# A change to a kernel

A Trainium2 kernel in raw Bass. Each change is traced through the code before it is run; then its result is given, and at the end why.

## The inputs

From the reference program:

~~~python
kernel_name = 'mk_dlrm_tower_d1_rec_r8_49f18b'
~~~

The reference program's inputs, by name, type and shape:

~~~text
r_dense_features: float32 [2048, 128]
ids: int32 [2048, 26]
tbl_0: float32 [125000, 128]
tbl_1: float32 [12500, 128]
tbl_2: float32 [1250, 128]
tbl_3: float32 [1250, 128]
tbl_4: float32 [1250, 128]
tbl_5: float32 [1000, 128]
tbl_6: float32 [1000, 128]
tbl_7: float32 [12500, 128]
tbl_8: float32 [12500, 128]
tbl_9: float32 [1250, 128]
tbl_10: float32 [12500, 128]
tbl_11: float32 [1250, 128]
tbl_12: float32 [1000, 128]
tbl_13: float32 [12500, 128]
tbl_14: float32 [1000, 128]
tbl_15: float32 [12500, 128]
tbl_16: float32 [12500, 128]
tbl_17: float32 [1250, 128]
tbl_18: float32 [12500, 128]
tbl_19: float32 [1250, 128]
tbl_20: float32 [1000, 128]
tbl_21: float32 [1000, 128]
tbl_22: float32 [1250, 128]
tbl_23: float32 [1000, 128]
tbl_24: float32 [1250, 128]
tbl_25: float32 [1250, 128]
W_top1: float32 [607, 512]
b_top1: float32 [512]
W_top2: float32 [512, 256]
b_top2: float32 [256]
W_top3: float32 [256, 1]
~~~

## The kernel

This version passes the check below.

~~~python
import concourse.bass as bass
from concourse import mybir
from contextlib import ExitStack
P = 128
def rectangles(n):
    room = -(-n * (n - 1) // 2 // P) * P
    for rows in range(n, 0, -1):
        found, j1, at = [], n, 0
        while j1 > 1:
            for r in range(min(rows, j1 - 1), 0, -1):
                rest = (j1 - r) * (j1 - r - 1) // 2
                left, step = j1 - r - 1, max(r - 1, 1)
                least = (left // step) * step * (step - 1) // 2
                if at + r * (j1 - 1) + rest + least <= room:
                    break
            found.append((j1 - r, j1, at))
            at += r * (j1 - 1)
            j1 -= r
        if at <= room:
            return found, room
    raise ValueError(n)
def chunk_rows(n_rows):
    return max(r for r in range(1, P + 1) if n_rows % r == 0)
def dlrm_tower(nc, cold_ids, hot_ids, dense, cold, hot, w_dense, w_pairs, b1, w2, b2, w3, out):
    fp32, fp32r, int32 = mybir.dt.float32, mybir.dt.float32r, mybir.dt.int32
    ACT, ALU = mybir.ActivationFunctionType, mybir.AluOpType
    B, D = dense.shape
    HOT = len(hot)
    N = 1 + len(cold) + HOT
    NC = 1 + len(cold)
    H1, H2 = w2.shape[1] * P, w2.shape[2]
    M1, M2 = H1 // P, H2 // P
    TILES = B // P
    SIDES = 2
    STEPS = TILES // SIDES
    SB = SIDES * P
    RECTANGLES, PLACES = rectangles(N)
    C = PLACES // P
    Q = 4
    GROUPS = [range(q, min(q + Q, NC)) for q in range(0, NC, Q)]
    S = 32
    R = chunk_rows(hot[0].shape[0])
    CH = [t.shape[0] // R for t in hot]
    assert all(t.shape[0] % R == 0 for t in hot)
    NSTAGE = 3
    OH = 3
    PER_VISIT = 512 // SB
    LOTS = [range(h, min(h + PER_VISIT, HOT)) for h in range(0, HOT, PER_VISIT)]
    NT = 3
    LATE = len(GROUPS) - 2
    VISITS = [("T", side, q) for side in range(SIDES) for q in range(len(GROUPS))] \
        + [("hot", 0, m) for m in range(len(LOTS))]
    per_step = [len(range(k, len(VISITS), NT)) for k in range(NT)]
    before_loop = [0] * NT
    for n in range(len(VISITS) - len(LOTS), len(VISITS)):
        before_loop[n % NT] += 1
    def visit(i, what, side, q):
        n = VISITS.index((what, side, q))
        return n % NT, i * per_step[n % NT] + (before_loop[n % NT] + n // NT)
    def filled(i, side, q):
        n = VISITS.index(("T", side, q))
        return n % NT, i * len(range(n % NT, SIDES * len(GROUPS), NT)) + (n // NT + 1)
    def on_scalar(side, q):
        return side == 1 or q % 2 == 0
    BOTH, FIRST, SECOND = slice(0, SB), slice(0, P), slice(P, SB)
    ctx = ExitStack()
    with ctx:
        def sb(name, shape, dt=fp32):
            return ctx.enter_context(nc.sbuf_tensor(name, shape, dt))
        def pb(name):
            return ctx.enter_context(nc.psum_tensor(name, [P, 512], fp32))
        def sem(name):
            return ctx.enter_context(nc.semaphore(name))
        idx = [sb(f"idx{s}", [P, NC - 1], int32) for s in range(SIDES)]
        rows = [sb(f"rows{s}", [P, NC, D]) for s in range(SIDES)]
        featT = [sb(f"featT{s}", [P, P * N + S]) for s in range(SIDES)]
        square = sb("square", [P, N - 1, S])
        pairs = sb("pairs", [P, PLACES])
        pairsT = [sb(f"pairsT_{x}", [P, C, SB], fp32r) for x in ("high", "low")]
        denseT = [sb(f"denseT_{x}", [P, SB], fp32r) for x in ("high", "low")]
        hid1 = sb("hid1", [P, M1, SB])
        hid2 = sb("hid2", [P, M2, SB])
        y_row = sb("y_row", [1, B])
        ident = sb("ident", [P, P])
        row_no_int = sb("row_no_int", [P, max(CH)], int32)
        row_no = sb("row_no", [P, max(CH)])
        ids_wide = sb("ids_wide", [P, HOT, SB], int32)
        onehot = [sb(f"onehot{o}", [P, max(CH), SB], fp32r) for o in range(OH)]
        table = [[sb(f"table{h}_{x}", [P, CH[h], D], fp32r) for x in ("high", "low")] for h in range(HOT)]
        wd = [sb(f"wd_{x}", [P, H1], fp32r) for x in ("high", "low")]
        wp = [sb(f"wp_{x}", [P, C, H1], fp32r) for x in ("high", "low")]
        STAGE = max(2 * H1, max(CH) * D)
        stage = [sb(f"stage{s}", [P, STAGE]) for s in range(NSTAGE)]
        wd_sum = sb("wd_sum", [P, H1])
        w2s = sb("w2s", [P, M1, H2])
        w3s = sb("w3s", [P, M2])
        b1s = sb("b1s", [P, M1])
        b2s = sb("b2s", [P, M2])
        bankT = [pb(f"bankT{k}") for k in range(NT)]
        gram = ctx.enter_context(nc.psum_tensor("gram", [P, S, S], fp32))
        bankZ = pb("bankZ")
        bankH = [pb(f"bankH{k}") for k in range(2)]
        idx_loaded = [sem(f"idx_loaded{s}") for s in range(SIDES)]
        gathers_begun = sem("gathers_begun")
        dense_loaded = [sem(f"dense_loaded{s}") for s in range(SIDES)]
        rows_loaded = [[sem(f"rows_loaded{s}_{q}") for q in range(len(GROUPS))] for s in range(SIDES)]
        rows_used = [sem(f"rows_used{s}") for s in range(SIDES)]
        bankT_full = [sem(f"bankT_full{k}") for k in range(NT)]
        bankT_free = [sem(f"bankT_free{k}") for k in range(NT)]
        ident_zero = sem("ident_zero")
        ident_ready = sem("ident_ready")
        row_no_counted = sem("row_no_counted")
        row_no_ready = sem("row_no_ready")
        slack_ready = sem("slack_ready")
        small_loaded = sem("small_loaded")
        staged = [sem(f"staged{s}") for s in range(NSTAGE)]
        wd_summed = sem("wd_summed")
        high_ready = sem("high_ready")
        split_ready = sem("split_ready")
        ids_wide_loaded = sem("ids_wide_loaded")
        onehot_ready = sem("onehot_ready")
        onehot_used = sem("onehot_used")
        gram_full = sem("gram_full")
        square_ready = sem("square_ready")
        pairs_ready = sem("pairs_ready")
        bankZ_full = sem("bankZ_full")
        pairsT_high_ready = sem("pairsT_high_ready")
        pairsT_ready = sem("pairsT_ready")
        dense_high_ready = sem("dense_high_ready")
        denseT_ready = sem("denseT_ready")
        bankH_full = [sem(f"bankH_full{k}") for k in range(2)]
        hid1_ready = sem("hid1_ready")
        hid2_ready = sem("hid2_ready")
        y_taken = sem("y_taken")
        y_stored = sem("y_stored")
        ids_t = cold_ids.rearrange("(t p) f -> t p f", p=P)
        dense_t = dense.rearrange("(t p) d -> t p d", p=P)
        def staged_view(n, parts, width):
            return stage[n % NSTAGE][0:parts, 0:width]
        SPLITS = []
        for h in range(HOT):
            SPLITS.append((hot[h].rearrange("(c p) d -> p c d", p=R),
                           staged_view(len(SPLITS), R, CH[h] * D).rearrange("p (c d) -> p c d", d=D),
                           [table[h][x][0:R, :, :] for x in range(2)]))
        TABLES_SPLIT = len(SPLITS)
        for c in range(0, C, 2):
            m = min(2, C - c)
            SPLITS.append((w_pairs[:, c:c + m, :],
                           staged_view(len(SPLITS), P, m * H1).rearrange("p (c h) -> p c h", h=H1),
                           [wp[x][:, c:c + m, :] for x in range(2)]))
        DENSE_STAGE = len(SPLITS)
        dense_parts = stage[DENSE_STAGE % NSTAGE][:, 0:2 * H1].rearrange("p (a h) -> p a h", a=2)
        block = ctx.enter_context(nc.Block())
        def by_sample(side):
            return featT[side][:, 0:P * N].rearrange("p (b n) -> p b n", n=N)
        def wait(eng, semaphore, value):
            if not isinstance(value, int) or value > 0:
                eng.wait_ge(semaphore, value)
        @block.sync
        def _(sp):
            def load_tile(i, side):
                t = i * SIDES + side
                sp.dma_start(idx[side][:, :], ids_t[bass.ds(t, 1), :, :].rearrange("a p f -> p (a f)"))\
                  .then_inc(idx_loaded[side], 16)
                sp.dma_start(rows[side][:, 0, :], dense_t[bass.ds(t, 1), :, :].rearrange("a p d -> p (a d)"))\
                  .then_inc(dense_loaded[side], 16)
            def load_ids_wide(i):
                sp.dma_start(ids_wide[:, :, :], hot_ids[:, bass.ds(i * SB, SB)].partition_broadcast(P))\
                  .then_inc(ids_wide_loaded, 16)
            load_tile(0, 0)
            load_ids_wide(0)
            for n in range(DENSE_STAGE + 1):
                wait(sp, split_ready, n - NSTAGE + 1)
                view, src = (SPLITS[n][1], SPLITS[n][0]) if n < DENSE_STAGE else (dense_parts, w_dense)
                sp.dma_start(view, src).then_inc(staged[n % NSTAGE], 16)
                if n == NSTAGE - 1:
                    load_tile(0, 1)
            with sp.Fori(0, STEPS - 1) as i:
                sp.wait_ge(onehot_ready, (i + 1) * HOT)
                load_ids_wide(i + 1)
                for side in range(SIDES):
                    sp.wait_ge(rows_used[side], i + 1)
                    load_tile(i + 1, side)
            sp.wait_ge(y_taken, STEPS + 2)
            sp.dma_start(out.rearrange("b a -> a b"), y_row[:, :]).then_inc(y_stored, 16)
            sp.wait_ge(y_stored, 16)
        @block.gpsimd
        def _(pool):
            nc.gpsimd.memset(ident[:, :], 0.0).then_inc(ident_zero, 1)
            nc.gpsimd.iota(row_no_int[:, :], [[R, max(CH)]], base=0, channel_multiplier=1).then_inc(row_no_counted, 1)
            pool.wait_ge(ident_zero, 1)
            nc.gpsimd.affine_select(out=ident[:, :], in_=ident[:, :], compare_op=ALU.not_equal, fill=1.0,
                                    base=0, pattern=[[-1, P]], channel_multiplier=1).then_inc(ident_ready, 1)
            with pool.Fori(0, STEPS) as i:
                for side in range(SIDES):
                    pool.wait_ge(idx_loaded[side], i * 16 + 16)
                    nc.gpsimd.sem_inc(gathers_begun, 1)
                    for q, group in enumerate(GROUPS):
                        for slot in group:
                            if slot:
                                f = slot - 1
                                nc.gpsimd.indirect_dma_start(
                                    rows[side][:, slot, :], None, cold[f][:, :],
                                    bass.IndirectOffsetOnAxis(ap=idx[side][:, f:f + 1], axis=0),
                                ).then_inc(rows_loaded[side][q], 16)
        @block.tensor
        def _(pe):
            def hot_rows(i, m):
                k, before = visit(i, "hot", 0, m)
                wait(pe, bankT_free[k], before)
                for h in LOTS[m]:
                    pe.wait_ge(onehot_ready, (i + 1) * HOT + (h + 1))
                    o = bankT[k][:, (h - LOTS[m][0]) * SB:(h - LOTS[m][0] + 1) * SB]
                    hot1 = onehot[h % OH]
                    for c in range(CH[h]):
                        for x in range(2):
                            last = nc.tensor.matmul(o, table[h][x][0:R, c, :], hot1[0:R, c, :],
                                                    start=c == x == 0, stop=c == CH[h] - 1 and x == 1)
                    last.then_inc(onehot_used, 1)
            def transpose_group(i, side, q):
                k, before = visit(i, "T", side, q)
                gathered = len([slot for slot in GROUPS[q] if slot])
                pe.wait_ge(rows_loaded[side][q], i * (16 * gathered) + 16 * gathered)
                if q == 0:
                    pe.wait_ge(dense_loaded[side], i * 16 + 16)
                wait(pe, bankT_free[k], before)
                for n, slot in enumerate(GROUPS[q]):
                    last = nc.tensor.transpose(bankT[k][:, n * P:(n + 1) * P], rows[side][:, slot, :], ident[:, :])
                last.then_inc(bankT_full[k], 1)
            def products(i, side):
                upto = VISITS.index(("T", side, len(GROUPS) - 1))
                for k in range(NT):
                    pe.wait_ge(bankT_free[k], i * per_step[k] + (before_loop[k] + len(range(k, upto + 1, NT))))
                x = featT[side]
                for g in range(S):
                    for a in range(P // S):
                        at = (a * S + g) * N
                        last = nc.tensor.matmul(gram[a * S:(a + 1) * S, g, 0:N - 1], x[:, at:at + S],
                                                x[:, at + 1:at + N], start=True, stop=True)
                        if g == a == 0:
                            last.then_inc(rows_used[side], 1)
                last.then_inc(gram_full, 1)
            def transpose_pairs(i, side):
                pe.wait_ge(pairs_ready, i * SIDES + (side + 1))
                if side:
                    pe.wait_ge(pairsT_ready, i * SIDES + side)
                for c in range(C):
                    last = nc.tensor.transpose(bankZ[:, c * P:(c + 1) * P], pairs[:, c * P:(c + 1) * P], ident[:, :])
                last.then_inc(bankZ_full, 1)
            def layer1(n, cols, half):
                if half:
                    pe.wait_ge(y_taken, n + 1)
                for m in (2 * half, 2 * half + 1):
                    w, wide = slice(m * P, (m + 1) * P), cols.stop - cols.start
                    o = bankH[half][:, (m % 2) * wide:(m % 2 + 1) * wide]
                    blocks = [([wd[x][:, w] for x in range(2)], [denseT[x][:, cols] for x in range(2)])]
                    blocks += [([wp[x][:, c, w] for x in range(2)], [pairsT[x][:, c, cols] for x in range(2)])
                               for c in range(C)]
                    for b, (weight, value) in enumerate(blocks):
                        nc.tensor.matmul(o, weight[0], value[0], start=b == 0, stop=False)
                        nc.tensor.matmul(o, weight[0], value[1], start=False, stop=False)
                        last = nc.tensor.matmul(o, weight[1], value[0], start=False, stop=b == C)
                last.then_inc(bankH_full[half], 1)
            def layer2(n, cols):
                pe.wait_ge(hid1_ready, n * 2 + 2)
                wide = cols.stop - cols.start
                for m in range(M2):
                    for c in range(M1):
                        last = nc.tensor.matmul(bankH[0][:, m * wide:(m + 1) * wide], w2s[:, c, m * P:(m + 1) * P],
                                                hid1[:, c, cols], start=c == 0, stop=c == M1 - 1)
                last.then_inc(bankH_full[0], 1)
            def layer3(n, cols):
                pe.wait_ge(hid2_ready, n + 1)
                for c in range(M2):
                    last = nc.tensor.matmul(bankH[1][0:1, 0:cols.stop - cols.start], w3s[:, c:c + 1],
                                            hid2[:, c, cols], start=c == 0, stop=c == M2 - 1)
                last.then_inc(bankH_full[1], 1)
            def network(n, cols):
                layer1(n, cols, 0)
                layer1(n, cols, 1)
                layer2(n, cols)
                layer3(n, cols)
            def step(i, first=False, last=False):
                def second_tile(groups):
                    for q in groups:
                        transpose_group(i, 1, q)
                for q in range(len(GROUPS)):
                    transpose_group(i, 0, q)
                if not first:
                    pe.wait_ge(pairsT_ready, i * SIDES)
                    pe.wait_ge(denseT_ready, i * SIDES)
                    layer1(i - 1, BOTH, 0)
                    layer1(i - 1, BOTH, 1)
                products(i, 0)
                if not last:
                    second_tile(range(len(GROUPS)))
                    transpose_pairs(i, 0)
                if not first:
                    layer2(i - 1, BOTH)
                if last:
                    transpose_pairs(i, 0)
                    layer3(i - 1, BOTH)
                    second_tile(range(LATE))
                    pe.wait_ge(pairsT_ready, i * SIDES + 1)
                    pe.wait_ge(denseT_ready, i * SIDES + 1)
                    network(i, FIRST)
                    second_tile(range(LATE, len(GROUPS)))
                products(i, 1)
                if last:
                    transpose_pairs(i, 1)
                    return
                if not first:
                    layer3(i - 1, BOTH)
                for m in range(len(LOTS)):
                    if m == 2:
                        transpose_pairs(i, 1)
                    hot_rows(i, m)
            for side in range(SIDES):
                pe.wait_ge(slack_ready, side + 1)
            for m in range(len(LOTS)):
                hot_rows(-1, m)
            pe.wait_ge(ident_ready, 1)
            pe.wait_ge(split_ready, len(SPLITS) + 1)
            pe.wait_ge(small_loaded, 4 * 16)
            step(0, first=True)
            with pe.Fori(1, STEPS - 1) as i:
                step(i)
            step(STEPS - 1, last=True)
            pe.wait_ge(pairsT_ready, STEPS * SIDES)
            pe.wait_ge(denseT_ready, STEPS * SIDES)
            network(STEPS, SECOND)
        def copy_group(i, eng, copy, side, q):
            k, count = filled(i, side, q)
            eng.wait_ge(bankT_full[k], count)
            group = GROUPS[q]
            src = bankT[k][:, 0:len(group) * P].rearrange("p (n b) -> p n b", b=P)
            dst = by_sample(side)[:, :, group[0]:group[-1] + 1].rearrange("p b n -> p n b")
            copy(dst, src).then_inc(bankT_free[k], 1)
        @block.scalar
        def _(act):
            nc.scalar.sem_inc(y_taken, 1)
            for dst, src in ((w2s[:, :, :], w2), (w3s[:, :], w3), (b1s[:, :], b1), (b2s[:, :], b2)):
                act.dma_start(dst, src).then_inc(small_loaded, 16)
            def high(n, source, part):
                act.wait_ge(staged[n % NSTAGE], (n // NSTAGE + 1) * 16)
                nc.scalar.copy(part, source).then_inc(high_ready, 1)
            def copy_hot(i, m):
                k, _ = visit(i, "hot", 0, m)
                act.wait_ge(onehot_used, (i + 1) * HOT + (LOTS[m][-1] + 1))
                lot, first = LOTS[m], NC + LOTS[m][0]
                src = bankT[k][:, 0:len(lot) * SB].rearrange("p (n s b) -> p n s b", s=SIDES, b=P)
                for side in range(SIDES):
                    last = nc.scalar.copy(by_sample(side)[:, :, first:first + len(lot)].rearrange("p b n -> p n b"),
                                          src[:, :, side, :])
                last.then_inc(bankT_free[k], 1)
            def pairs_high(i, side):
                act.wait_ge(bankZ_full, i * SIDES + (side + 1))
                nc.scalar.copy(pairsT[0][:, :, side * P:(side + 1) * P],
                               bankZ[:, 0:C * P].rearrange("p (c b) -> p c b", b=P)).then_inc(pairsT_high_ready, 1)
            def hidden1(n, cols):
                wide = cols.stop - cols.start
                for half in range(2):
                    act.wait_ge(bankH_full[half], n * 2 + 1)
                    for m in (2 * half, 2 * half + 1):
                        last = nc.scalar.activation(hid1[:, m, cols], bankH[half][:, (m % 2) * wide:(m % 2 + 1) * wide],
                                                    ACT.Relu, bias=b1s[:, m:m + 1])
                    last.then_inc(hid1_ready, 1)
            def hidden2(n, cols):
                wide = cols.stop - cols.start
                act.wait_ge(bankH_full[0], n * 2 + 2)
                for m in range(M2):
                    last = nc.scalar.activation(hid2[:, m, cols], bankH[0][:, m * wide:(m + 1) * wide],
                                                ACT.Relu, bias=b2s[:, m:m + 1])
                last.then_inc(hid2_ready, 1)
            def result(n, start, wide):
                act.wait_ge(bankH_full[1], n * 2 + 2)
                nc.scalar.copy(y_row[:, bass.ds(start, wide)], bankH[1][0:1, 0:wide]).then_inc(y_taken, 1)
            def step(i, first=False, last=False):
                def copy_groups(side, groups):
                    for q in groups:
                        if on_scalar(side, q):
                            copy_group(i, act, nc.scalar.copy, side, q)
                copy_groups(0, range(len(GROUPS)))
                if not first:
                    hidden1(i - 1, BOTH)
                if not last:
                    copy_groups(1, range(len(GROUPS)))
                    pairs_high(i, 0)
                if not first:
                    hidden2(i - 1, BOTH)
                if last:
                    pairs_high(i, 0)
                    result(i - 1, (i - 1) * SB, SB)
                    copy_groups(1, range(LATE))
                    hidden1(i, FIRST)
                    hidden2(i, FIRST)
                    result(i, i * SB, P)
                    copy_groups(1, range(LATE, len(GROUPS)))
                    pairs_high(i, 1)
                    return
                if not first:
                    result(i - 1, (i - 1) * SB, SB)
                for m in range(len(LOTS)):
                    if m == 2:
                        pairs_high(i, 1)
                    copy_hot(i, m)
            for n, (_, view, parts) in enumerate(SPLITS[:TABLES_SPLIT]):
                high(n, view, parts[0])
            for n, (_, view, parts) in enumerate(SPLITS[TABLES_SPLIT:], TABLES_SPLIT):
                high(n, view, parts[0])
            act.wait_ge(wd_summed, 1)
            nc.scalar.copy(wd[0][:, :], wd_sum[:, :]).then_inc(high_ready, 1)
            for m in range(len(LOTS)):
                copy_hot(-1, m)
            act.wait_ge(small_loaded, 4 * 16)
            step(0, first=True)
            with act.Fori(1, STEPS - 1) as i:
                step(i)
            step(STEPS - 1, last=True)
            hidden1(STEPS, SECOND)
            hidden2(STEPS, SECOND)
            result(STEPS, STEPS * SB - P, P)
        @block.vector
        def _(dve):
            def low(n, source, parts):
                dve.wait_ge(high_ready, n + 1)
                nc.vector.tensor_tensor(parts[1], source, parts[0].bitcast(fp32), ALU.subtract)\
                  .then_inc(split_ready, 1)
            def onehots(i, h):
                if h == 0:
                    dve.wait_ge(ids_wide_loaded, i * 16 + 32)
                wait(dve, onehot_used, (i + 1) * HOT + (h - OH + 1))
                for c in range(CH[h]):
                    last = nc.vector.tensor_scalar(onehot[h % OH][0:R, c, :], ids_wide[0:R, h, :],
                                                   row_no[0:R, c:c + 1], None, ALU.is_equal)
                last.then_inc(onehot_ready, 1)
            def dense_parts_of(i, side):
                k, before = visit(i, "T", side, 0)
                dve.wait_ge(bankT_free[k], before + 1)
                source, mine = by_sample(side)[:, :, 0], slice(side * P, (side + 1) * P)
                nc.vector.tensor_copy(denseT[0][:, mine], source).then_inc(dense_high_ready, 1)
                dve.wait_ge(dense_high_ready, i * SIDES + (side + 1))
                nc.vector.tensor_tensor(denseT[1][:, mine], source, denseT[0][:, mine].bitcast(fp32),
                                        ALU.subtract).then_inc(denseT_ready, 1)
            def triangle(i, side):
                dve.wait_ge(gram_full, i * SIDES + (side + 1))
                nc.vector.transpose(square[:, :, :], gram[:, :, 0:N - 1].rearrange("p g j -> p j g"))\
                  .then_inc(square_ready, 1)
                dve.wait_ge(square_ready, i * SIDES + (side + 1))
                for j0, j1, at in RECTANGLES:
                    width = j1 - 1
                    last = nc.vector.tensor_copy(
                        pairs[:, at:at + (j1 - j0) * width].rearrange("p (j i) -> p j i", i=width),
                        square[:, j0 - 1:j1 - 1, 0:width])
                last.then_inc(pairs_ready, 1)
            def pairs_low(i, side):
                dve.wait_ge(pairsT_high_ready, i * SIDES + (side + 1))
                mine = slice(side * P, (side + 1) * P)
                nc.vector.tensor_tensor(pairsT[1][:, :, mine], bankZ[:, 0:C * P].rearrange("p (c b) -> p c b", b=P),
                                        pairsT[0][:, :, mine].bitcast(fp32), ALU.subtract).then_inc(pairsT_ready, 1)
            def step(i, last=False):
                def make(*which):
                    if not last:
                        for h in which:
                            onehots(i, h)
                for side in range(SIDES):
                    for q in range(len(GROUPS)):
                        if not on_scalar(side, q):
                            copy_group(i, dve, nc.vector.tensor_copy, side, q)
                    if side == 0:
                        make(*range(OH))
                        triangle(i, 0)
                        pairs_low(i, 0)
                        dense_parts_of(i, 0)
                dense_parts_of(i, 1)
                triangle(i, 1)
                make(*range(OH, HOT))
                pairs_low(i, 1)
            for side in range(SIDES):
                nc.vector.memset(featT[side][:, P * N:P * N + S], 0.0).then_inc(slack_ready, 1)
            dve.wait_ge(row_no_counted, 1)
            nc.vector.tensor_copy(row_no[:, :], row_no_int[:, :]).then_inc(row_no_ready, 1)
            dve.wait_ge(row_no_ready, 1)
            for h in range(HOT):
                _, view, parts = SPLITS[h]
                low(h, view, parts)
                dve.wait_ge(split_ready, h + 1)
                onehots(-1, h)
            for n, (_, view, parts) in enumerate(SPLITS[TABLES_SPLIT:], TABLES_SPLIT):
                low(n, view, parts)
            dve.wait_ge(staged[DENSE_STAGE % NSTAGE], (DENSE_STAGE // NSTAGE + 1) * 16)
            nc.vector.tensor_tensor(wd_sum[:, :], dense_parts[:, 0, :], dense_parts[:, 1, :], ALU.add)\
              .then_inc(wd_summed, 1)
            low(DENSE_STAGE, wd_sum[:, :], [wd[x][:, :] for x in range(2)])
            with dve.Fori(0, STEPS - 1) as i:
                step(i)
            step(STEPS - 1, last=True)
N_TABLES = 26
N_HOT = 7
def kernel(**inputs):
    import numpy as _np
    import concourse.bacc as _bacc
    from concourse import mybir as _mybir
    from concourse.bass_utils import run_bass_kernel_spmd as _run
    dense, ids = _np.asarray(inputs["r_dense_features"]), _np.asarray(inputs["ids"])
    tables = [_np.asarray(inputs[f"tbl_{f}"]) for f in range(N_TABLES)]
    w1, w2, w3 = (_np.asarray(inputs[n]) for n in ("W_top1", "W_top2", "W_top3"))
    d, n, h1, h2 = dense.shape[1], N_TABLES + 1, w1.shape[1], w2.shape[1]
    by_size = sorted(range(N_TABLES), key=lambda f: len(tables[f]))
    hot, cold = sorted(by_size[:N_HOT]), sorted(by_size[N_HOT:])
    feature = [0] + [1 + f for f in cold + hot]
    found, places = rectangles(n)
    w_pairs = _np.zeros((places, h1), w1.dtype)
    row = {}
    for i in range(n):
        for j in range(i + 1, n):
            row[i, j] = d + len(row)
    for j0, j1, at in found:
        for j in range(j0, j1):
            for i in range(j):
                pair = tuple(sorted((feature[i], feature[j])))
                w_pairs[at + (j - j0) * (j1 - 1) + i] = w1[row[pair]]
    w_pairs = w_pairs.reshape(-1, P, h1).transpose(1, 0, 2)
    w_dense = _np.stack([w1[0:d], w1[d + len(row):]], axis=1)
    arrays = {
        "cold_ids": ids[:, cold], "hot_ids": ids[:, hot].T, "dense": dense,
        **{f"tbl_{f}": tables[f] for f in range(N_TABLES)},
        "w_dense": w_dense, "w_pairs": w_pairs,
        "b1": _np.asarray(inputs["b_top1"]).reshape(-1, P).T,
        "w2": w2.reshape(-1, P, h2).transpose(1, 0, 2),
        "b2": _np.asarray(inputs["b_top2"]).reshape(-1, P).T,
        "w3": w3.reshape(-1, P).T,
    }
    nc = _bacc.Bacc("TRN2", target_bir_lowering=False, num_devices=1)
    given = {k: _np.ascontiguousarray(a) for k, a in arrays.items()}
    ap = {k: nc.dram_tensor(f"in_{k}", a.shape, _mybir.dt.from_np(a.dtype), kind="ExternalInput").ap()
          for k, a in given.items()}
    out = nc.dram_tensor("out_y", (dense.shape[0], 1), _mybir.dt.float32, kind="ExternalOutput").ap()
    dlrm_tower(nc, ap["cold_ids"], ap["hot_ids"], ap["dense"], [ap[f"tbl_{f}"] for f in cold],
               [ap[f"tbl_{f}"] for f in hot], ap["w_dense"], ap["w_pairs"],
               ap["b1"], ap["w2"], ap["b2"], ap["w3"], out)
    r = _run(nc, [{f"in_{k}": a for k, a in given.items()}], core_ids=[0])
    return r.results[0]["out_y"]
~~~

## The check

Each version is built for the chip and then run in the instruction-level simulator with its race detector on. The run must end, and the outputs must be finite and agree with the reference within bounds. A version can fail by a data race, a semaphore race, a deadlock, NaN or inf, wrong values, a read of memory that it has not written, or a refusal by the build. The simulator fills memory that was never written with NaN and refuses most reads of bytes that still belong to an earlier tile. The race detector takes semaphore waits and drains, with what follows from them, as order. Queue order serves between TensorE's matmuls and transposes, except in the row-tile case below; on another engine it does not order a compute instruction's write after an earlier compute instruction's read, whatever the distance. It also counts as data races, when nothing orders them, two engines on one PSUM bank and 32-partition quadrant, reads included; two matmuls from different row tiles of one tiling mode into one bank and quadrant; and two Pool instructions in which different Q7 cores both read or both write the same 16 partitions, the cores being counted from each operand's start partition. A wait on an engine's compute instruction covers its earlier compute instructions. Most reads of SBUF or PSUM bytes last written under another tensor's name are refused, padding included.

## Change 1, to the kernel above

~~~diff
--- before.py
+++ after.py
@@ -42,12 +42,12 @@
     R = chunk_rows(hot[0].shape[0])
     CH = [t.shape[0] // R for t in hot]
     assert all(t.shape[0] % R == 0 for t in hot)
+    AHEAD = 2
     NSTAGE = 3
     OH = 3
     PER_VISIT = 512 // SB
     LOTS = [range(h, min(h + PER_VISIT, HOT)) for h in range(0, HOT, PER_VISIT)]
     NT = 3
-    LATE = len(GROUPS) - 2
     VISITS = [("T", side, q) for side in range(SIDES) for q in range(len(GROUPS))] \
         + [("hot", 0, m) for m in range(len(LOTS))]
     per_step = [len(range(k, len(VISITS), NT)) for k in range(NT)]
@@ -275,11 +275,6 @@
                     last = nc.tensor.matmul(bankH[1][0:1, 0:cols.stop - cols.start], w3s[:, c:c + 1],
                                             hid2[:, c, cols], start=c == 0, stop=c == M2 - 1)
                 last.then_inc(bankH_full[1], 1)
-            def network(n, cols):
-                layer1(n, cols, 0)
-                layer1(n, cols, 1)
-                layer2(n, cols)
-                layer3(n, cols)
             def step(i, first=False, last=False):
                 def second_tile(groups):
                     for q in groups:
@@ -300,14 +295,15 @@
                 if last:
                     transpose_pairs(i, 0)
                     layer3(i - 1, BOTH)
-                    second_tile(range(LATE))
+                    second_tile(range(len(GROUPS)))
                     pe.wait_ge(pairsT_ready, i * SIDES + 1)
                     pe.wait_ge(denseT_ready, i * SIDES + 1)
-                    network(i, FIRST)
-                    second_tile(range(LATE, len(GROUPS)))
-                products(i, 1)
-                if last:
+                    layer1(i, FIRST, 0)
+                    products(i, 1)
+                    layer1(i, FIRST, 1)
                     transpose_pairs(i, 1)
+                    layer2(i, FIRST)
+                    layer3(i, FIRST)
                     return
                 if not first:
                     layer3(i - 1, BOTH)
@@ -328,7 +324,10 @@
             step(STEPS - 1, last=True)
             pe.wait_ge(pairsT_ready, STEPS * SIDES)
             pe.wait_ge(denseT_ready, STEPS * SIDES)
-            network(STEPS, SECOND)
+            layer1(STEPS, SECOND, 0)
+            layer1(STEPS, SECOND, 1)
+            layer2(STEPS, SECOND)
+            layer3(STEPS, SECOND)
         def copy_group(i, eng, copy, side, q):
             k, count = filled(i, side, q)
             eng.wait_ge(bankT_full[k], count)
@@ -391,12 +390,11 @@
                 if last:
                     pairs_high(i, 0)
                     result(i - 1, (i - 1) * SB, SB)
-                    copy_groups(1, range(LATE))
+                    copy_groups(1, range(len(GROUPS)))
                     hidden1(i, FIRST)
+                    pairs_high(i, 1)
                     hidden2(i, FIRST)
                     result(i, i * SB, P)
-                    copy_groups(1, range(LATE, len(GROUPS)))
-                    pairs_high(i, 1)
                     return
                 if not first:
                     result(i - 1, (i - 1) * SB, SB)
@@ -404,14 +402,17 @@
                     if m == 2:
                         pairs_high(i, 1)
                     copy_hot(i, m)
-            for n, (_, view, parts) in enumerate(SPLITS[:TABLES_SPLIT]):
-                high(n, view, parts[0])
+            for h in range(HOT):
+                high(h, SPLITS[h][1], SPLITS[h][2][0])
+                if h >= AHEAD and (h - AHEAD) % PER_VISIT == PER_VISIT - 1:
+                    copy_hot(-1, (h - AHEAD) // PER_VISIT)
+                    copied = (h - AHEAD) // PER_VISIT + 1
+            for m in range(copied, len(LOTS)):
+                copy_hot(-1, m)
             for n, (_, view, parts) in enumerate(SPLITS[TABLES_SPLIT:], TABLES_SPLIT):
                 high(n, view, parts[0])
             act.wait_ge(wd_summed, 1)
             nc.scalar.copy(wd[0][:, :], wd_sum[:, :]).then_inc(high_ready, 1)
-            for m in range(len(LOTS)):
-                copy_hot(-1, m)
             act.wait_ge(small_loaded, 4 * 16)
             step(0, first=True)
             with act.Fori(1, STEPS - 1) as i:
~~~

### Trace

1. The diff, in order.
 - Constants: adds `AHEAD = 2`, drops `LATE`.
 - PE helpers: drops `network`.
 - PE `step`: the last step runs all five second-tile groups at once, then interleaves `layer1`, `products(i, 1)`, `transpose_pairs(i, 1)`, `layer2`, `layer3`. The unindented `products(i, 1)` and the second `if last:` are removed. Touches bankT, bankH, gram, bankZ, `gram_full`, `rows_used`.
 - PE tail: `network(STEPS, SECOND)` written out as four calls.
 - ACT `step`, last branch: all second-tile copies first, `pairs_high(i, 1)` between `hidden1` and `hidden2`.
 - ACT prologue: `copy_hot(-1, m)` interleaved with the table `high` calls.

2. Numbers. `HOT` = 7, `N` = 27, `NC` = 20, so `GROUPS` has 5 entries. `SB` = 256, `PER_VISIT` = 2, `LOTS` = [0,1],[2,3],[4,5],[6]. `VISITS` has 14 entries: T at n = 0..9, hot at 10..13. `per_step` = [5, 5, 4], `before_loop` = [1, 2, 1]. 351 pairs round up to 384 places, so `C` = 3.

3. Names. `LATE` had uses in PE `step` and ACT `step`; both are rewritten. `network` had two callers, both replaced. `copied` is set at h = 3 and h = 5, so it is 2 before `range(copied, len(LOTS))`. No name is left undefined.

4. ACT prologue: can the early `copy_hot` block a `high` that it depends on? After `high(3)`, `copy_hot(-1, 0)` waits `onehot_used` >= 0·7 + 2 = 2. That needs PE hot rows 0 and 1, which need `onehot_ready` 2, hence `low(1)` and `high_ready` >= 2, already issued. After `high(5)`, `copy_hot(-1, 1)` waits for 4, which needs `high(3)` and `onehots(-1, 3)`, whose own wait is `onehot_used` >= 1. The copies for lots 2 and 3 follow `high(6)`. PE lot 3 uses bank 1 with before = -5 + 2 + 4 = 1, supplied by `copy_hot(-1, 0)`. No cycle there.

5. Memory in that prologue: `copy_hot` writes featT columns 0..P·N, while the DVE memset writes P·N..P·N+S, so they are disjoint. Each bank is read after `onehot_used`, and bank 1 is refilled only after `bankT_free[1]` >= 1. This is ordered.

6. Last step, i = STEPS-1, on bankH. `layer1(i, FIRST, 0)` overwrites bankH[0] after `layer3(i-1)` has waited `hid2_ready` >= i, which covers the `hidden2(i-1)` read. `layer1(i, FIRST, 1)` waits `y_taken` >= i+1, given by `result(i-1)`, placed before the ACT copies. `layer3(i, FIRST)` follows `layer2`, whose `hid1_ready` >= 2i+2 covers the bankH[1] reads.

7. Last step, gram and bankZ. `products(i, 1)` overwrites gram after `transpose_pairs(i, 0)` waited `pairs_ready` >= 2i+1, which covers the DVE read of gram. `transpose_pairs(i, 1)` waits `pairsT_ready` >= 2i+1, covering the reads of bankZ by both engines. `pairs_high(i, 1)` writes pairsT columns 128..255, while `layer1(i, FIRST, ...)` reads 0..127.

8. Last step, progress. ACT order is `result(i-1)`, copies n = 5..9, `hidden1(i)`, `pairs_high(i, 1)`, `hidden2(i)`, `result(i)`. PE order is transposes n = 5..9, layer1 half 0, products, layer1 half 1, pairs transpose, layer2, layer3. Transpose n = 8 waits `bankT_free[2]` >= 4i+3, which the ACT copy of n = 5 gives. The two orders match, so the last step taken alone would finish.

9. The removed lines: which steps ran them? Before, `products(i, 1)` stood outside any `if`, between the last branch and the second `if last:`, so every step issued it. Now the only `products(i, 1)` stands inside the `if last:` block that ends in `return`. A non-last step goes: `products(i, 0)`, `second_tile(...)`, `transpose_pairs(i, 0)`, `layer2` if not first, then `layer3` if not first, then the `LOTS` loop. Is side 1 multiplied elsewhere? No other call in the tensor block does it.

10. Follow step(0, first=True). `products(0, 0)` raises `gram_full` to 1. DVE in step 0 runs `make(0, 1, 2)`, `triangle(0, 0)` on `gram_full` >= 1, `pairs_low(0, 0)` and both `dense_parts_of` calls. It then reaches `triangle(0, 1)`, which waits `gram_full` >= 0·2 + 2 = 2. Only `last.then_inc(gram_full, 1)` in `products` raises that semaphore, and it remains 1.

11. Does PE reach another `products` meanwhile? `hot_rows(0, 0)` needs `onehot_ready` >= 8 and 9, available from 7 + 3 = 10. `hot_rows(0, 1)` takes h = 2 at 10, then h = 3 waits for 11. That comes from `make(*range(OH, HOT))`, which stands after `triangle(0, 1)` on DVE. So PE waits on DVE and DVE on PE. Even without that, `transpose_pairs(0, 1)` at m == 2 would wait `pairs_ready` >= 2 from the same triangle.

12. The other engines stop too. ACT `copy_hot(0, 1)` waits `onehot_used` >= 7 + 4 = 11, while PE has given 10. SP waits `rows_used[1]` >= 1, which only `products(0, 1)` would raise. No engine can advance the others.

13. Could something else fail first? `copy_hot(0, 0)` writes featT[0] hot columns after `onehot_used` >= 9, issued by PE after `products(0, 0)`, so those reads are covered. featT[1] has no reader by then. SP's reload of `ids_wide` waits `onehot_ready` >= 7, which covers the prologue's reads. No race or stale read appears before the stop.

14. Forecast: the prologue and the last branch hold together, but the second-side products are lost from every step except the last. `step(0, first=True)` always runs without them, so DVE at `gram_full` >= 2 and PE at `onehot_ready` >= 11 should wait on each other on every schedule. A deadlock is expected.

Verdict before the run: it deadlocks (chance of passing: 2 in 100).

### Result

The version deadlocked.

~~~text
DeadlockException: Deadlock detected!
simulate(): machine quiescent with 53 timeline(s) still parked — deadlock:
  core 0 I-1754: parked on SemWait { wait: SyncWait { sync_type: semaphore, id: 137, ant_name: Some("onehot_used"), wait_mode: sem_ge_imm, wait_value: Some(11), wait_reg: None }, receive_overhead_ns: 8 }
  core 0 I-197: parked on SemWait { wait: SyncWait { sync_type: semaphore, id: 101, ant_name: Some("idx_loaded1"), wait_mode: sem_ge_reg, wait_value: None, wait_reg: Some("Pool_tmp_135") }, receive_overhead_ns: 8 }
  core 0 I-2103: parked on SemWait { wait: SyncWait { sync_type: semaphore, id: 138, ant_name: Some("gram_full"), wait_mode: sem_ge_reg, wait_value: None, wait_reg: Some("DVE_tmp_2098") }, receive_overhead_ns: 7 }
[cut]
~~~

## Trying a fix

Steps 9 to 12 found it. `onehot_used` parked at 11 is `copy_hot(0, 1)`; the `gram_full` wait in a DVE register is likely `triangle(0, 1)`, and `idx_loaded1` follows from missing `rows_used[1]`. The message is cut. Non-last steps need `products(i, 1)` before `layer3`.

~~~diff
--- before.py
+++ after.py
@@ -306,4 +306,5 @@
                     layer3(i, FIRST)
                     return
+                products(i, 1)
                 if not first:
                     layer3(i - 1, BOTH)
~~~

Every non-last step again raises `gram_full` and `rows_used[1]` for side 1, at the place the passing kernel used, while the last branch returns first and keeps its single call. Counts therefore match on every engine. The remaining risk is a fault in the reordered last step or the ACT prologue that the deadlock hid; steps 4 to 8 hold on recount, for bankH, gram, bankZ and pairsT alike. Chance of passing: 93 in 100.

The patched version passed the check.

The run confirms that the side-1 products were missing and that the rest of the change passes with them; it was not run on a chip. The patch cures the fault and gives up no part of the change. "before `layer3`" is a choice, not a need: by the code the call could also stand after `layer3(i - 1, BOTH)`, ahead of the `LOTS` loop, a place not run.

## Why change 1 failed

The rule comes from the code: a wait needs increments that some engine can still issue. Before the change `products(i, 1)` stood outside both `if last:` blocks of the PE `step`, so every step supplied the increments for side 1. A chip would hang too (not run); the Trainium skill lists unsatisfiable semaphore waits among the usual causes of hangs.

The trace in hindsight. The forecast was right, by the true cause. Step 9 decided it by asking which steps had run the removed line, and steps 10 to 12 gave the counts.

Step 13 is false at "featT[1] has no reader by then": `dense_parts_of(0, 1)` stands before `triangle(0, 1)` on DVE and reads `by_sample(1)[:, :, 0]`. It reads feature column 0, while `copy_hot(0, 0)` writes columns from `NC` = 20 on, so the bytes differ and the finding is untouched.

The pass of the patched version settles, for the simulator, that the reordered last step and the interleaved ACT prologue of steps 4 to 8 run clean. No step rested on left-out lines.

To carry over. When a line on the path common to all steps is moved into a branch that only some steps take, here the last step's, list every other step that ran it and check which semaphores, here `gram_full` and `rows_used[1]`, lose an increment there that a wait still counts on.
